# A change to a kernel

A Trainium2 kernel in raw Bass for eight cores. Each change is traced through the code before it is run; then its result is given, and at the end why.

## The inputs

From the reference program:

~~~python
kernel_name = 'mk_seq_preln_d1_jaxref_r8_61cbba'
_drawn_inputs = setup_inputs
def setup_inputs(seed: int=0):
    np.random.seed(seed)
    _w = jnp.asarray
    def _L0_attn_setup():
        import jax, jax.numpy as jnp
        import numpy as np
        B, S, D = (4, 256, 128)
        H, K = (16, 64)
        EPS = 0.001
        key = jax.random.key(seed)
        ks = jax.random.split(key, 11)
        s = 0.02
        return {'x': jax.random.normal(ks[0], (B, S, D), jnp.float32), 'Wq': jax.random.normal(ks[1], (D, H, K), jnp.float32) * s, 'bq': jnp.zeros((H, K), jnp.float32), 'Wk': jax.random.normal(ks[2], (D, H, K), jnp.float32) * s, 'bk': jnp.zeros((H, K), jnp.float32), 'Wv': jax.random.normal(ks[3], (D, H, K), jnp.float32) * s, 'bv': jnp.zeros((H, K), jnp.float32), 'Wo': jax.random.normal(ks[4], (H, K, D), jnp.float32) * s, 'bo': jnp.zeros((D,), jnp.float32), 'gamma': jnp.ones((D,), jnp.float32), 'beta': jnp.zeros((D,), jnp.float32)}
    _L0_attn_in = _L0_attn_setup()
    def _L0_ffn_setup():
        import jax, jax.numpy as jnp
        import numpy as np
        B, S, D = (4, 256, 128)
        EXP = 4
        H = EXP * D
        E = 8
        TOP_K = 2
        key = jax.random.key(seed)
        ks = jax.random.split(key, 8)
        scale1 = 1.0 / np.sqrt(D)
        scale2 = 1.0 / np.sqrt(H)
        x = jax.random.normal(ks[0], (B, S, D), dtype=jnp.float32)
        W1 = jax.random.uniform(ks[1], (E, D, H), jnp.float32, -scale1, scale1)
        b1 = jax.random.uniform(ks[2], (E, H), jnp.float32, -scale1, scale1)
        W2 = jax.random.uniform(ks[3], (E, H, D), jnp.float32, -scale2, scale2)
        b2 = jax.random.uniform(ks[4], (E, D), jnp.float32, -scale2, scale2)
        Wr = jax.random.uniform(ks[5], (D, E), jnp.float32, -scale1, scale1)
        br = jax.random.uniform(ks[6], (E,), jnp.float32, -scale1, scale1)
        return {'input_emb': x, 'W1': W1, 'b1': b1, 'W2': W2, 'b2': b2, 'Wr': Wr, 'br': br}
    _L0_ffn_in = _L0_ffn_setup()
    _d = {'L0_attn_x': _L0_attn_in['x'], 'L0_attn_Wq': _L0_attn_in['Wq'], 'L0_attn_bq': _L0_attn_in['bq'], 'L0_attn_Wk': _L0_attn_in['Wk'], 'L0_attn_bk': _L0_attn_in['bk'], 'L0_attn_Wv': _L0_attn_in['Wv'], 'L0_attn_bv': _L0_attn_in['bv'], 'L0_attn_Wo': _L0_attn_in['Wo'], 'L0_attn_bo': _L0_attn_in['bo'], 'L0_attn_gamma': _L0_attn_in['gamma'], 'L0_attn_beta': _L0_attn_in['beta'], 'L0_ffn_W1': _L0_ffn_in['W1'], 'L0_ffn_b1': _L0_ffn_in['b1'], 'L0_ffn_W2': _L0_ffn_in['W2'], 'L0_ffn_b2': _L0_ffn_in['b2'], 'L0_ffn_Wr': _L0_ffn_in['Wr'], 'L0_ffn_br': _L0_ffn_in['br']}
    _x0 = _d['L0_attn_x']
    _d['L0_attn_x'] = jax.random.normal(jax.random.fold_in(jax.random.key(seed), 1), (4, 1024, 128), dtype=_x0.dtype)
    del _x0
    return _d
def setup_inputs(seed=0):
    import zlib
    import numpy as np
    out = dict(_drawn_inputs(seed))
    spreads = {'L0_attn_bq': (0.0, 0.8),
     'L0_attn_bk': (0.0, 0.8),
     'L0_attn_bv': (0.0, 0.1),
     'L0_attn_bo': (0.0, 0.1),
     'L0_attn_gamma': (1.0, 0.2),
     'L0_attn_beta': (0.0, 0.1)}
    factors = {'L0_attn_Wq': 8.0,
     'L0_attn_Wk': 8.0,
     'L0_attn_Wv': 8.0,
     'L0_ffn_b1': 7.641,
     'L0_ffn_b2': 6.454}
    for name, (base, spread) in spreads.items():
        noise = np.random.default_rng([zlib.crc32(name.encode()), seed]).standard_normal(out[name].shape)
        drawn = base * np.exp(spread * noise) if base else spread * noise
        out[name] = jnp.asarray(drawn.astype(out[name].dtype))
    for name, factor in factors.items():
        out[name] = (out[name] * factor).astype(out[name].dtype)
    return out
~~~

## The kernel

This version passes the check below. Parts that the changes do not touch are left out, as marked.

~~~python
from contextlib import ExitStack
import numpy as np
import concourse.bass as bass
from concourse import mybir
ALU = mybir.AluOpType
ACT = mybir.ActivationFunctionType
AX = mybir.AxisListType
F32 = mybir.dt.float32
F16 = mybir.dt.float16
BF16 = mybir.dt.bfloat16
P = 128
CORES = 8
HEADS, HEAD = 16, 64
HK = HEADS * HEAD
EXPERTS, HIDDEN = 8, 512
PAIRS = HEADS // 2
KEYS, QUERIES = 1024, 512
KT, QT = KEYS // P, QUERIES // P
HALF = QUERIES // 2
HT = HALF // P
FC = HIDDEN // P
UNITS = EXPERTS * FC
ATTN_EPS, LN_EPS = 1e-3, 1e-5
SCALE = HEAD ** -0.5
HEADROOM = 8.0
# ... lines 26 to 28 left out
COLS = DUP0 + 4
G0, BETA0, BO0, BR0 = 0, P, 2 * P, 3 * P
ROWS = BR0 + EXPERTS
WF = 2 * P
SLOTS_STAGE = 4
LATE = 9
STEPS = 8
TOTAL = PAIRS * STEPS
LAG = 3
RING = 4
STACKS = 3
SPLIT = PAIRS - 2
def step_parts(g):
    p, s = divmod(g, STEPS)
    if p < SPLIT:
        return p, s // 4, range(2 * (s % 4), 2 * (s % 4) + 2), 0, QUERIES
    half, r = divmod(g - SPLIT * STEPS, STEPS)
    return SPLIT + r // 4, r // 2 % 2, range(4 * (r % 2), 4 * (r % 2) + 4), half * HALF, HALF
def closes(g):
    return step_parts(g)[2][-1] == KT - 1
CLOSING = [g for g in range(TOTAL) if closes(g)]
CLOSED = {(step_parts(g)[0], step_parts(g)[3] // HALF): n + 1 for n, g in enumerate(CLOSING)}
CLOSE_BANK = [6] * (2 * SPLIT) + [6, 5] * 3 + [6, 4]
FIRST_USE = {}
# ... lines 53 to 56 left out
FIRST = [(0, "k0"), (0, "q"), (0, "k1"), (1, "k0"), (1, "k1"), (1, "q"), (0, "v0")]
FIRST_BANK = [2, 3, 6, 7, 2, 3, 6]
BY_BANK6 = (0, "v1")
BY_POOL = FIRST[2:]
# ... lines 61 to 71 left out
CTX_BEHIND, LAST_USE = ("ctx", PAIRS - 1, 0), ("ctx", PAIRS - 1, 1)
PROJ = list(FIRST)
USES = [("proj",) + FIRST[3], ("rows", 0, 0)]
# ... lines 75 to 82 left out
PROJ_AT = {what: i for i, what in enumerate(PROJ)}
LOW_AT = {what: i for i, what in enumerate(what for what in PROJ if what not in BY_POOL)}
ROWS_AT = {what[1:]: i for i, what in enumerate(u for u in USES if u[0] == "rows")}
CTX_AT = {what[1:]: i for i, what in enumerate(u for u in USES if u[0] == "ctx")}
FIRST_MAX, NATURAL_MAX = 8, 6
NATURAL = set(range(NATURAL_MAX)) | set(range(8, 12))
MAX_DONE = [8, 8, 9, 10, 12, 14, 15, 16]
MAX_FASTER = 44
def max_tiles(g):
    def done(i):
        if i < 0:
            return FIRST_MAX
        return MAX_DONE[i] if i < STEPS else min(i + 9 + max(0, min(i - MAX_FASTER, 4)), 8 * PAIRS)
    return range(done(g - 1), done(g))
UNIT, UNIT_BEFORE = {}, {}
_last = {}
def _take(use, unit):
    UNIT[use], UNIT_BEFORE[use] = unit, _last.get(unit)
    _last[unit] = use
# ... lines 102 to 107 left out
def scores_first(g):
    return g == 1
def close_first(g):
    return g >= TOTAL - 4
def low_by_vector(g):
    return (STEPS <= g < MAX_FASTER and g % 4 == 3) or g in (53, 55, 56, 58, 60, 61, 63)
def lows_done(g, by_vector):
    return sum(1 for i in range(g + 1) if low_by_vector(i) == by_vector)
LOADS_BEHIND_ROWS = {STEPS - 2: (1, 2), 2 * STEPS - 3: (3, 4), 3 * STEPS - 3: (5, 6), 4 * STEPS - 3: (7, 8)}
LATE_STEP = {min(4 + 6 * i, 50): i for i in range(LATE)}
WARM = 20
WARM_BETWEEN = 3, 2
HLAG = 6
HBUF = 8
SLOTS = 2 * UNITS
LOGITS, LOGITS_SHIFTED, LOGITS_EXP, ROUTING = (2, 29), (3, 30), (4, 32), (6, 34)
ROUTING_REST, ROUTING_T, B2_TERM = (8, 35), (14, UNITS + 14), (16, UNITS + 16)
CONTEXT_LEFT, PAIR_BEFORE_LAST = {2: TOTAL - 2, 3: TOTAL - 1}, 4
LAST_CTX, LAST_OUT, NORM_B, RESIDUAL_B, NORMALISE_B, X2_B = 5, 8, 11, 17, 22, 25
X2_BANK = (3, 7)
HIGH_A, LOW_B, HIGH_C = 0, 32, 64
STACK_ROWS = HIGH_C + EXPERTS
ROUTING_STACK = HLAG + FC, 36
def hidden_low_by_vector(u):
    return u % 4 == 3
def hidden_lows(u, by_vector):
    return sum(1 for i in range(u + 1) if hidden_low_by_vector(i) == by_vector)
def build_program():
    nc = bass.Bass("TRN2", target_bir_lowering=False)
    dram = {}
    for name, shape in (("x", [P, KT, P]), ("w_first", [P, 3, WF]), ("w_rest", [P, 3, HK - WF]),
                        ("cols", [P, COLS]), ("rows", [1, ROWS]), ("wr", [P, EXPERTS]),
                        ("b2", [EXPERTS, P]), ("late", [LATE, P, HK])):
        dram[name] = nc.dram_tensor(name, shape, F32, kind="ExternalInput").ap()
    out = nc.dram_tensor("out", [P, QT, P], F32, kind="ExternalOutput").ap()
    stack = ExitStack()
    with stack:
        def sb(name, shape, dt):
            return stack.enter_context(nc.sbuf_tensor(name, shape, dt))
        def sem(name):
            return stack.enter_context(nc.semaphore(name))
        psum = stack.enter_context(nc.psum_tensor("psum", [P, 8, 512], F32))
        ident, ident16 = sb("ident", [P, P], F32), sb("ident16", [P, P], F16)
        xb = sb("xb", [P, KT, P], F32)
        xn = sb("xn", [P, KT, P], F32)
        xT_hi, xT_lo = sb("xT_hi", [P, KEYS], F16), sb("xT_lo", [P, KEYS], F16)
        cols = sb("cols_sb", [P, COLS], F32)
        rows = sb("rows_sb", [P, ROWS], F32)
        wr_sb, b2_sb = sb("wr_sb", [P, EXPERTS], F32), sb("b2_sb", [STACK_ROWS, P], F32)
        b2_stack = sb("b2_stack", [STACK_ROWS, P], F16)
        neg_half = sb("neg_half", [P, KT], F32)
        stage = sb("stage", [P, SLOTS_STAGE, HK], F32)
        w_hi, w_lo = sb("w_hi", [P, 3, HK], F16), sb("w_lo", [P, 3, HK], F16)
        late_hi, late_lo = sb("late_hi", [P, LATE, HK], F16), sb("late_lo", [P, LATE, HK], F16)
        st, mv = sb("st", [P, KT, 6], F32), sb("mv", [P, KT, 2], F32)
        var_eps, rstd = sb("var_eps", [P, KT], F32), sb("rstd", [P, KT], F32)
        q_nat, k_nat = sb("q_nat", [P, 2, 2, QUERIES], F16), sb("k_nat", [P, 2, 2, KEYS], F16)
        q_both = sb("q_both", [P, STACKS, 2, 2, QUERIES], F16)
        q_stack, q_max = q_both[:, :, :, 0, :], q_both[:, :, :, 1, :]
        k_stack = sb("k_stack", [P, STACKS, 2, KEYS], F16)
        k_one = sb("k_one", [P, STACKS, 2, KEYS], F16)
        v_ext = sb("v_ext", [P, 2, KT, 2, V1 + 1], F16)
        mcol, mrow = sb("mcol", [P, 2, 2, QT], F32), sb("mrow", [QT, 2, 2, P], F16)
        probs, probs_lo = sb("probs", [P, RING, 2 * 512], F32), sb("probs_lo", [P, RING, 2 * 512], F16)
        rden = sb("rden", [P, 2, QT], F32)
        ctx = sb("ctx", [P, 2, QT, P], F32)
        cT_hi, cT_lo = sb("cT_hi", [P, PAIRS, QUERIES], F16), sb("cT_lo", [P, PAIRS, QUERIES], F16)
        y = sb("y", [P, QT, P], F32)
        st2, mv2 = sb("st2", [P, QT, 6], F32), sb("mv2", [P, 2, QT, 2], F32)
        var_eps2, rstd2 = sb("var_eps2", [P, 2, QT], F32), sb("rstd2", [P, 2, QT], F32)
        x2 = sb("x2", [P, QT, P], F32)
        x2T = sb("x2T", [P, QUERIES], F32)
        x2_hi, x2_lo = sb("x2_hi", [P, QUERIES], F16), sb("x2_lo", [P, QUERIES], F16)
        lg, lg2, ex, rest, wsel, rt = (sb(n, [P, QT, EXPERTS], F32)
                                       for n in ("lg", "lg2", "ex", "rest", "wsel", "rt"))
        top, rs = sb("top", [P, QT, 8], F32), sb("rs", [P, 2, QT], F32)
        rt_stack, rT = sb("rt_stack", [P, QT, STACK_ROWS], F16), sb("rT", [STACK_ROWS, QUERIES], F16)
        h32, h_lo = sb("h32", [P, HBUF, HALF], F32), sb("h_lo", [P, HBUF, HALF], F16)
        def high_half(ap):
            return ap.bitcast(BF16).rearrange("p (n two) -> p n two", two=2)[:, :, 1]
        s_x = [sem(f"x_loaded{i}") for i in range(2)]
        s_w0, s_w0r = sem("pair0_kq_weights_loaded"), sem("other_first_weights_loaded")
        s_table = sem("act_table_used")
        s_w1 = [sem(f"rest_of_{n}_weights_loaded") for n in "kqv"]
        s_cols, s_small = sem("bias_cols_loaded"), sem("small_loaded")
        s_late = [sem(f"late_loaded{i}") for i in range(SLOTS_STAGE)]
        s_ident16, s_b2_clear, s_b2_high, s_b2_low = (sem(n) for n in ("ident16_ready", "b2_cleared", "b2_hi_ready",
                                                                       "b2_lo_ready"))
        s_stack_clear, s_rt_high, s_rt_stack = (sem(n) for n in ("routing_stack_cleared", "routing_hi_ready",
                                                                 "routing_stack_ready"))
        s_ident0, s_ident, s_half = sem("ident_cleared"), sem("ident_ready"), sem("neg_half_ready")
        s_ones, s_one = sem("ones_rows_ready"), sem("ones_columns_ready")
        s_var, s_rstd = sem("ln1_variance"), sem("ln1_rstd")
        s_xn = sem("ln1_tile_done")
        s_xT, s_xTh, s_xTl = sem("xT_in_psum"), sem("xT_hi_ready"), sem("xT_lo_ready")
        s_w0h, s_w0l = sem("w0_hi_ready"), sem("w0_lo_ready")
        s_wh, s_whp, s_wl = sem("w_hi_ready"), sem("w_hi_by_gpsimd"), sem("w_lo_ready")
        s_lwh, s_lwl = sem("late_hi_ready"), sem("late_lo_ready")
        s_bo, s_beta = sem("bo_added"), sem("beta_added")
        s_pj, s_phi, s_plo = sem("projected"), sem("projection_hi"), sem("projection_lo")
        s_c32, s_plp = sem("projection_float32"), sem("projection_lo_by_gpsimd")
        s_kq = [sem(f"stacks_placed{b}") for b in range(STACKS)]
        s_lo1 = [sem(f"second_stacks_placed{b}") for b in range(STACKS)]
# ... lines 211 to 229 left out
        def low_done(what):
            if what in BY_POOL:
                return s_plp, BY_POOL.index(what) + 1
            return s_plo, LOW_AT[what] + 1
        def projection_read(what):
            if what == (0, "k1"):
                return s_c32, 1
            return (s_phi, PROJ_AT[what] + 1) if what in BY_POOL else low_done(what)
        def unit_free(use):
            before = UNIT_BEFORE[use]
            return (s_exp, before[1] + 1) if before[0] == "scores" else (s_red, before[1] + 1)
        def unit_banks(use):
            return psum[:, 2 * UNIT[use]:2 * UNIT[use] + 2, :]
        def chunk32(k):
            return probs[:, 1 + k % 6 // 2, k % 2 * 512:(k % 2 + 1) * 512]
        def bank7_free(use):
            before = USES[USES.index(use) - 1]
            if before[0] == "proj":
                return projection_read(before[1:])
            if before[0] == "rows":
                return s_mr, ROWS_AT[before[1:]] + 1
            return s_ctl, CTX_AT[before[1:]] + 1
        def placed_before(pair):
            return pair // STACKS + 1
        def stacks_placed(pair):
            return s_kq[pair % STACKS], 16 * 8 * placed_before(pair)
        def second_stacks_placed(pair):
            return s_lo1[pair % STACKS], 16 * 2 * placed_before(pair)
        def proj_bank(i):
            if PROJ[i] == BY_BANK6:
                return 6
            return FIRST_BANK[i] if i < len(FIRST) else 7
        WHICH = {"k": 0, "q": 1, "v": 2}
        def ctx_queries(pair, half):
            return slice(0, QUERIES) if pair < SPLIT else slice(HALF * half, HALF * (half + 1))
        FIRST_PART = [(slice(0, 2), slice(P, WF)), (2, slice(0, WF))]
        def pair_bias(pair, piece):
            c = (BQ0 if piece[0] == "q" else BK0) + pair
            return cols[:, c:c + 1]
        def sync_program(sp):
            for i in range(2):
                sp.dma_start(xb[:, QT * i:QT * (i + 1), :], dram["x"][:, QT * i:QT * (i + 1), :]).then_inc(s_x[i], 16)
            sp.dma_start(stage[:, 0:2, 0:P], dram["w_first"][:, 0:2, 0:P]).then_inc(s_w0, 16)
            sp.dma_start(cols[:], dram["cols"]).then_inc(s_cols, 16)
            sp.dma_start(stage[:, 0:2, P:WF], dram["w_first"][:, 0:2, P:WF]).then_inc(s_w0r, 16)
            sp.dma_start(stage[:, 2, 0:WF], dram["w_first"][:, 2, :]).then_inc(s_w0r, 16)
            for n in range(3):
                sp.dma_start(stage[:, n, WF:HK], dram["w_rest"][:, n, :]).then_inc(s_w1[n], 16)
            def load_late(i):
                sp.dma_start(stage[:, (3 + i) % SLOTS_STAGE, :], dram["late"][i]).then_inc(s_late[(3 + i) % SLOTS_STAGE], 16)
# ... lines 280 to 285 left out
            def place_k_high(pair):
                b = pair % STACKS
                sp.wait_ge(s_phi, PROJ_AT[pair, "k1"] + 1)
                for h in range(2):
                    r = slice(h * HEAD, (h + 1) * HEAD)
                    sp.dma_start(k_stack[0:HEAD, b, h, :], k_nat[r, pair % 2, 0, :]).then_inc(s_kq[b], 16)
                    sp.dma_start(k_stack[HEAD:P, b, h, :], k_nat[r, pair % 2, 0, :]).then_inc(s_kq[b], 16)
            def place_k_low(pair):
                b = pair % STACKS
                if pair == 0:
                    sp.wait_ge(*low_done((0, "k0")))
                sp.wait_ge(*low_done((pair, "k1")))
                for h in range(2):
                    sp.dma_start(k_one[0:HEAD, b, h, :],
                                 k_nat[h * HEAD:(h + 1) * HEAD, pair % 2, 1, :]).then_inc(s_lo1[b], 16)
            def place_q_high(pair):
                b = pair % STACKS
                sp.wait_ge(s_phi, PROJ_AT[pair, "q"] + 1)
                for h in range(2):
                    high = q_nat[h * HEAD:(h + 1) * HEAD, pair % 2, 0, :].unsqueeze(1).to_broadcast([HEAD, 2, QUERIES])
                    sp.dma_start(q_both[0:HEAD, b, h, :, :], high).then_inc(s_kq[b], 16)
            def place_q_low(pair):
                b = pair % STACKS
                sp.wait_ge(*low_done((pair, "q")))
                for h in range(2):
                    sp.dma_start(q_stack[HEAD:P, b, h, :],
                                 q_nat[h * HEAD:(h + 1) * HEAD, pair % 2, 1, :]).then_inc(s_kq[b], 16)
# ... lines 313 to 320 left out
            for g in range(TOTAL):
# ... lines 322 to 331 left out
                if g in LOADS_BEHIND_ROWS:
                    sp.wait_ge(s_row[0], 16 * (use[1] + 1))
                    for i in LOADS_BEHIND_ROWS[g]:
                        if i < SLOTS_STAGE:
                            sp.wait_ge(s_wl, i + 2)
                        else:
                            sp.wait_ge(s_lwl, i - SLOTS_STAGE + 1)
                        load_late(i)
            for a in range(2):
                sp.wait_ge(s_cb, EXPERTS * (a + 1))
                sp.dma_start(out[:, HT * a:HT * (a + 1), :], xb[:, HT * a:HT * (a + 1), :]).then_inc(s_out[a], 16)
            for a in range(2):
                sp.wait_ge(s_out[a], 16)
        def project(pe, what):
# ... lines 346 to 358 left out
            else:
                c = slice(512, 1024) if piece[:2] == "k1" else slice(0, 512)
                pe.matmul(psum[:, bank, :], wh, xT_hi[:, c], start=True, stop=False)
                if what == (0, "k0"):
                    pe.wait_ge(s_w0l, 1)
                pe.matmul(psum[:, bank, :], wl, xT_hi[:, c], start=False, stop=False)
                if what in ((0, "k0"), (0, "k1")):
                    pe.wait_ge(s_xTl, 1 + int(piece[1]))
                ins = pe.matmul(psum[:, bank, :], wh, xT_lo[:, c], start=False, stop=True)
            ins.then_inc(s_pj, 1)
        def tensor_program(pe):
            pe.wait_ge(s_ident, 1)
            def keep_warm(n):
                for i in range(n):
                    pe.matmul(psum[:, 5, 0:P], ident[:], ident[:], start=True, stop=True)
            keep_warm(WARM)
            for i in range(2):
                for t in range(QT):
                    pe.wait_ge(s_xn, QT * i + t + 1)
                    ins = pe.transpose(psum[:, i, t * P:(t + 1) * P], xn[:, QT * i + t, :], ident[:])
                ins.then_inc(s_xT, 1)
                keep_warm(WARM_BETWEEN[i])
            def max_tile(m):
                pair, h, t = m // 8, m // 4 % 2, m % 4
                b = pair % STACKS
                if m in NATURAL:
                    pe.wait_ge(s_phi, PROJ_AT[pair, "k1" if pair == 0 else "q"] + 1)
                    r = slice(h * HEAD, (h + 1) * HEAD)
                    q, k = q_nat[r, pair, 0, :], k_nat[r, pair, 0, :]
                else:
                    pe.wait_ge(*stacks_placed(pair))
# ... lines 390 to 396 left out
            def rows_of_max(pair, h):
                pe.wait_ge(s_red, 8 * pair + 4 * h + 4)
                pe.wait_ge(*bank7_free(("rows", pair, h)))
                pe.transpose(psum[0:QT, 7, 0:P], mcol[:, pair % 2, h, :], ident[:]).then_inc(s_mt, 1)
            def transpose_ctx(pair, half, use):
                pe.wait_ge(s_ctx, CLOSED[pair, half])
                pe.wait_ge(*bank7_free(use))
                for t in range(QT) if pair < SPLIT else range(HT * half, HT * (half + 1)):
                    ins = pe.transpose(psum[:, 7, t * P:(t + 1) * P], ctx[:, pair % 2, t, :], ident[:])
                ins.then_inc(s_ct, 1)
# ... lines 407 to 430 left out
            def third_unit_free(pe):
                pe.wait_ge(s_red, 8 * PAIRS)
                pe.wait_ge(s_exp, 1 + max(g for g in range(TOTAL) if UNIT["scores", g] == 2))
# ... lines 434 to 486 left out
            def transpose_x2(a):
                pe.wait_ge(s_x2, a + 1)
                if a == 0:
                    pe.wait_ge(s_exp, TOTAL)
                else:
                    pe.wait_ge(s_ctl, len(CTX_AT))
                for t in range(HT):
                    ins = pe.transpose(psum[:, X2_BANK[a], t * P:(t + 1) * P], x2[:, HT * a + t, :], ident[:])
                ins.then_inc(s_x2t, 1)
            def first_projection(i):
                if i == 0:
                    pe.wait_ge(s_xTh, 1)
                if i == 2:
                    pe.wait_ge(s_xTh, 2)
                if FIRST[i] in ((1, "k0"), (0, "v0")):
                    pe.wait_ge(s_wl, 1 if FIRST[i][0] == 1 else 2)
                if FIRST_BANK[i] in FIRST_BANK[:i]:
                    before = max(j for j in range(i) if FIRST_BANK[j] == FIRST_BANK[i])
                    pe.wait_ge(*projection_read(FIRST[before]))
                project(pe, FIRST[i])
            for i in range(3):
                first_projection(i)
            max_tile(0)
            max_tile(1)
            first_projection(3)
            first_projection(4)
            max_tile(2)
            first_projection(5)
# ... lines 515 to 520 left out
            for g in range(TOTAL + 1):
# ... lines 522 to 524 left out
                if use and use[0] == "proj":
                    if use[1] == 2 and use[2] in ("k0", "q", "v0"):
                        pe.wait_ge(s_wl, 3 + WHICH[use[2][0]])
                    if use[1:] == BY_BANK6:
                        pe.wait_ge(*projection_read((0, "v0")))
# ... lines 530 to 563 left out
            def transpose_routing(a):
                pe.wait_ge(s_rt_stack, a + 1)
                pe.wait_ge(s_ident16, 1)
                for t in range(HT):
                    ins = pe.transpose(psum[0:STACK_ROWS, 6, t * P // 2:(t + 1) * P // 2].bitcast(F16),
                                       rt_stack[:, HT * a + t, :], ident16[:])
                ins.then_inc(s_rtt, 1)
            def b2_term(a):
                pe.wait_ge(s_rts, a + 1)
                pe.wait_ge(s_b2_low, 1)
                for t in range(HT):
                    ins = pe.matmul(psum[:, 6, t * P:(t + 1) * P], rT[:, (HT * a + t) * P:(HT * a + t + 1) * P],
                                    b2_stack[:], start=True, stop=True)
                ins.then_inc(s_b2, 1)
# ... lines 578 to 637 left out
                    transpose_routing(u // UNITS)
                if u in B2_TERM:
                    b2_term(u // UNITS)
                if u >= HLAG:
                    second_product(u - HLAG)
        def scalar_program(act):
            act.wait_ge(s_half, 1)
            nc.scalar.activation(rt[:, 0, :], neg_half[:], ACT.Copy).then_inc(s_table, 1)
            def first_weights_high(part):
                n, c = FIRST_PART[part]
                act.wait_ge(s_w0r, 32)
                nc.scalar.activation(w_hi[:, n, c], stage[:, n, c], ACT.Copy).then_inc(s_wh, 1)
            def x_high(i):
                act.wait_ge(s_xT, i + 1)
                nc.scalar.activation(xT_hi[:, i * 512:(i + 1) * 512], psum[:, i, :], ACT.Copy).then_inc(s_xTh, 1)
            def projection_high(what):
                i = PROJ_AT[what]
                pair, piece = what
                act.wait_ge(s_pj, i + 1)
                src = psum[:, proj_bank(i), :]
                bias = None
                if piece[0] != "v":
                    bias = pair_bias(pair, piece)
                if what == (0, "k1"):
                    nc.scalar.activation(k_nat[:, 0, 0, 512:1024], src, ACT.Identity, bias=bias).then_inc(s_phi, 1)
                    nc.scalar.activation(chunk32(0), src, ACT.Identity, bias=bias).then_inc(s_c32, 1)
                    return
                if what in BY_POOL:
                    k = BY_POOL.index(what)
                    if bias is None:
                        nc.scalar.activation(chunk32(k), src, ACT.Copy).then_inc(s_c32, 1)
                    else:
                        nc.scalar.activation(chunk32(k), src, ACT.Identity, bias=bias).then_inc(s_c32, 1)
                if piece[0] == "v":
                    c = int(piece[1])
                    if pair >= 2:
                        last = max(g for g in range(TOTAL) if step_parts(g)[0] == pair - 2)
                        act.wait_ge(s_pv, last + 1)
                    nc.scalar.activation(v_ext[:, pair % 2, 4 * c:4 * c + 4, :, 0:HEAD],
                                         src.rearrange("p (t h k) -> p t h k", t=4, h=2), ACT.Copy).then_inc(s_phi, 1)
                    return
                if pair >= 2:
                    act.wait_ge(*stacks_placed(pair - 2))
                if (pair, piece) == (2, "k0"):
                    act.wait_ge(s_mx, NATURAL_MAX)
                if (pair, piece) == (3, "k0"):
                    act.wait_ge(s_mx, 12)
                if piece == "q":
                    nc.scalar.activation(q_nat[:, pair % 2, 0, :], src, ACT.Identity, bias=bias).then_inc(s_phi, 1)
                else:
                    c = int(piece[1])
                    nc.scalar.activation(k_nat[:, pair % 2, 0, c * 512:(c + 1) * 512], src, ACT.Identity,
                                         bias=bias).then_inc(s_phi, 1)
            def rows_of_max(pair, h):
                i = ROWS_AT[pair, h]
                act.wait_ge(s_mt, i + 1)
                if pair >= 2:
                    act.wait_ge(s_row[h], 16 * (pair - 1))
                nc.scalar.activation(mrow[:, pair % 2, h, :], psum[0:QT, 7, 0:P], ACT.Copy,
                                     bias=HEADROOM / SCALE, scale=-1.0).then_inc(s_mr, 1)
                act.wait_ge(s_mr, i + 1)
                act.dma_start(q_max[HEAD:HEAD + 1, pair % STACKS, h, :], mrow[:, pair % 2, h, :]).then_inc(s_row[h], 16)
            def ctx_high(pair, half):
                q = ctx_queries(pair, half)
                act.wait_ge(s_ct, CTX_AT[pair, half] + 1)
                nc.scalar.activation(cT_hi[:, pair, q], psum[:, 7, q], ACT.Identity,
                                     bias=cols[:, BV0 + pair:BV0 + pair + 1]).then_inc(s_cth, 1)
            act.wait_ge(s_w0, 16)
            nc.scalar.activation(w_hi[:, 0:2, 0:P], stage[:, 0:2, 0:P], ACT.Copy).then_inc(s_w0h, 1)
            x_high(0)
            first_weights_high(0)
            x_high(1)
            first_weights_high(1)
            act.wait_ge(s_cols, 16)
            for i in range(6):
                projection_high(FIRST[i])
            rows_of_max(0, 0)
            projection_high(FIRST[6])
            def read_bank7(use):
                if use and use[0] == "proj":
                    projection_high(use[1:])
                elif use and use[0] == "rows":
                    rows_of_max(use[1], use[2])
                elif use and use[0] == "ctx":
                    ctx_high(use[1], use[2])
            for g in range(TOTAL):
                use = through_bank7(g)
                if not scores_first(g) and use != CTX_BEHIND:
                    read_bank7(use)
                act.wait_ge(s_S, g + 1)
                if g >= RING:
                    act.wait_ge(s_pv, g - RING + 1)
                elif g > 0:
                    act.wait_ge(s_plp, min(2 * g, len(BY_POOL)))
                nc.scalar.activation(probs[:, g % RING, :],
                                     unit_banks(("scores", g)).rearrange("p a b -> p (a b)"),
                                     ACT.Exp, scale=SCALE).then_inc(s_exp, 1)
                if scores_first(g) or use == CTX_BEHIND:
                    read_bank7(use)
                if g in LATE_STEP:
                    i = LATE_STEP[g]
                    act.wait_ge(s_late[(3 + i) % SLOTS_STAGE], 16 * (i // SLOTS_STAGE + 1))
                    nc.scalar.activation(late_hi[:, i, :], stage[:, (3 + i) % SLOTS_STAGE, :], ACT.Copy).then_inc(s_lwh, 1)
            def x2_high(a):
                act.wait_ge(s_x2t, a + 1)
                q = slice(a * HALF, (a + 1) * HALF)
                nc.scalar.activation(x2_hi[:, q], psum[:, X2_BANK[a], 0:HALF], ACT.Copy).then_inc(s_x2h, 1)
            def x2_full(a):
                q = slice(a * HALF, (a + 1) * HALF)
                act.wait_ge(s_x2l, a + 1)
                nc.scalar.activation(x2T[:, q], psum[:, X2_BANK[a], 0:HALF], ACT.Copy).then_inc(s_x2f, 1)
            def logits_exp(a):
                act.wait_ge(s_lgr, a + 1)
                tt = slice(HT * a, HT * (a + 1))
                nc.scalar.activation(ex[:, tt, :], lg2[:, tt, :], ACT.Exp).then_inc(s_le, 1)
            def routing_copy(a):
                act.wait_ge(s_rtt, a + 1)
                nc.scalar.activation(rT[:, a * HALF:(a + 1) * HALF], psum[0:STACK_ROWS, 6, 0:HALF // 2].bitcast(F16),
                                     ACT.Copy).then_inc(s_rts, 1)
# ... lines 757 to 759 left out
            for u in range(SLOTS):
                act.wait_ge(s_h, u + 1)
                if u >= HBUF:
                    act.wait_ge(s_w2, u - HBUF + 1)
                s = u % UNITS
                nc.scalar.activation(h32[:, u % HBUF, :], psum[:, u % 3, 0:HALF], ACT.Relu,
                                     bias=cols[:, B10 + s:B10 + s + 1]).then_inc(s_h32, 1)
                if u == LOGITS_EXP[0]:
                    logits_exp(0)
# ... lines 769 to 777 left out
        def gpsimd_program(pool):
            nc.gpsimd.memset(ident[:], 0.0).then_inc(s_ident0, 1)
            nc.gpsimd.memset(neg_half[:], -0.5).then_inc(s_half, 1)
            pool.wait_ge(s_ident0, 1)
            nc.gpsimd.affine_select(out=ident[:], in_=ident[:], compare_op=ALU.not_equal, fill=1.0, base=0,
                                    pattern=[[-1, P]], channel_multiplier=1).then_inc(s_ident, 1)
            pool.wait_ge(s_half, 1)
            pool.wait_ge(s_ident, 1)
            two_ones = float(np.array([1, 1], np.float16).view(np.float32)[0])
            for b in range(STACKS):
                nc.gpsimd.memset(k_one[HEAD:HEAD + 1, b, :, :].rearrange("p h k -> p (h k)").bitcast(F32),
                                 two_ones).then_inc(s_ones, 1)
            pool.wait_ge(s_ones, STACKS)
            def first_root(i):
                pool.wait_ge(s_var, i + 1)
                tt = slice(QT * i, QT * (i + 1))
                nc.gpsimd.tensor_tensor(rstd[:, tt], var_eps[:, tt], neg_half[:, tt], ALU.pow).then_inc(s_rstd, 1)
            def weights_high(n):
                pool.wait_ge(s_w1[n], 16)
                nc.gpsimd.tensor_copy(w_hi[:, n, WF:HK], stage[:, n, WF:HK]).then_inc(s_whp, 1)
            def first_weights_low(part):
                n, c = FIRST_PART[part]
                pool.wait_ge(s_wh, part + 1)
                nc.gpsimd.tensor_tensor(w_lo[:, n, c], stage[:, n, c], w_hi[:, n, c], ALU.subtract).then_inc(s_wl, 1)
            def weights_low(n):
                c = slice(WF, HK)
                pool.wait_ge(s_whp, 1 + n)
                nc.gpsimd.tensor_tensor(w_lo[:, n, c], stage[:, n, c], w_hi[:, n, c], ALU.subtract).then_inc(s_wl, 1)
            def projection_low(what):
                k = BY_POOL.index(what)
                pair, piece = what
                pool.wait_ge(s_c32, k + 1)
                pool.wait_ge(s_phi, PROJ_AT[what] + 1)
                if piece[0] == "v":
                    c = int(piece[1])
                    ve = v_ext[:, pair % 2, 4 * c:4 * c + 4, :, :]
                    nc.gpsimd.tensor_tensor(ve[:, :, :, HEAD + 1:V1],
                                            chunk32(k).rearrange("p (t h k) -> p t h k", t=4, h=2),
                                            ve[:, :, :, 0:HEAD], ALU.subtract).then_inc(s_plp, 1)
                    return
                nat, o = (q_nat[:, pair % 2], 0) if piece == "q" else (k_nat[:, pair % 2], int(piece[1]) * 512)
                nc.gpsimd.tensor_tensor(nat[:, 1, o:o + 512], chunk32(k), nat[:, 0, o:o + 512],
                                        ALU.subtract).then_inc(s_plp, 1)
            first_root(0)
            first_root(1)
            pool.wait_ge(s_w0l, 1)
            for part in range(2):
                first_weights_low(part)
            weights_high(0)
            weights_low(0)
            for what in BY_POOL[:4]:
                projection_low(what)
            weights_high(1)
            weights_low(1)
            projection_low(BY_POOL[4])
            def add_rows():
                pool.wait_ge(s_small, 80)
                nc.gpsimd.tensor_copy(ident16[:], ident[:]).then_inc(s_ident16, 1)
                nc.gpsimd.tensor_copy(b2_stack[:], b2_sb[:]).then_inc(s_b2_high, 1)
                pool.wait_ge(s_ident16, 1)
                pool.wait_ge(s_b2_high, 1)
                c = slice(HIGH_C, HIGH_C + EXPERTS)
                nc.gpsimd.tensor_tensor(b2_stack[c, :], b2_sb[c, :], b2_stack[c, :], ALU.subtract).then_inc(s_b2_low, 1)
                pool.wait_ge(s_b2_low, 1)
                pool.wait_ge(s_xT, 2)
                pool.wait_ge(s_xn, QT)
                own = slice(0, QT)
                nc.gpsimd.tensor_tensor(xn[:, own, :], xn[:, own, :],
                                        rows[:, BO0:BO0 + P].unsqueeze(1).to_broadcast([P, QT, P]), ALU.add).then_inc(s_bo, 1)
                nc.gpsimd.tensor_tensor(xb[:, own, :], xb[:, own, :],
                                        rows[:, BETA0:BETA0 + P].unsqueeze(1).to_broadcast([P, QT, P]),
                                        ALU.add).then_inc(s_beta, 1)
            def root(a, which):
                pool.wait_ge(s_v2, 2 * a + which + 1)
                tt = slice(HT * a, HT * (a + 1))
                nc.gpsimd.tensor_tensor(rstd2[:, which, tt], var_eps2[:, which, tt], neg_half[:, tt],
                                        ALU.pow).then_inc(s_r2, 1)
            for g in range(TOTAL):
# ... lines 856 to 859 left out
                if g == TOTAL - 2:
                    root(0, 1)
                    pool.wait_ge(s_x2, 1)
                if not low_by_vector(g):
                    pool.wait_ge(s_exp, g + 1)
                    p = probs[:, g % RING, :]
                    nc.gpsimd.tensor_tensor(probs_lo[:, g % RING, :], p, high_half(p), ALU.subtract).then_inc(s_lop, 1)
                if g == STEPS - 2:
                    weights_high(2)
                    weights_low(2)
                if g in LATE_STEP:
                    i = LATE_STEP[g]
                    pool.wait_ge(s_lwh, i + 1)
                    nc.gpsimd.tensor_tensor(late_lo[:, i, :], stage[:, (3 + i) % SLOTS_STAGE, :], late_hi[:, i, :],
                                            ALU.subtract).then_inc(s_lwl, 1)
            for u in range(SLOTS):
# ... lines 876 to 879 left out
                if not hidden_low_by_vector(u):
                    pool.wait_ge(s_h32, u + 1)
                    h = h32[:, u % HBUF, :]
                    nc.gpsimd.tensor_tensor(h_lo[:, u % HBUF, :], h, high_half(h), ALU.subtract).then_inc(s_hlp, 1)
        def vector_program(dve):
            links = [0]
            def link(ins):
                links[0] += 1
                ins.then_inc(s_ch, 1)
                dve.wait_ge(s_ch, links[0])
            def variance(tiles, st_, mv_, ve, eps):
                for t in tiles:
                    ins = nc.vector.bn_aggr(mv_[:, t, :], st_[:, t, :])
                link(ins)
                tt = slice(tiles[0], tiles[-1] + 1)
                return nc.vector.tensor_scalar(ve[:, tt], mv_[:, tt, 1], eps, None, ALU.add)
            nc.vector.memset(v_ext[:, :, :, :, HEAD:HEAD + 1], 1.0).then_inc(s_one, 1)
            nc.vector.memset(b2_sb[:], 0.0).then_inc(s_b2_clear, 1)
            nc.vector.memset(rt_stack[:], 0.0).then_inc(s_stack_clear, 1)
            def statistics(i):
                tiles = range(QT * i, QT * (i + 1))
                dve.wait_ge(s_x[i], 16)
                for t in tiles:
                    ins = nc.vector.bn_stats(st[:, t, :], xb[:, t, :])
                link(ins)
                variance(tiles, st, mv, var_eps, LN_EPS).then_inc(s_var, 1)
            def normalise(i):
                dve.wait_ge(s_rstd, i + 1)
                for t in range(QT * i, QT * (i + 1)):
                    nc.vector.tensor_scalar(xn[:, t, :], xb[:, t, :], mv[:, t, 0:1], rstd[:, t:t + 1],
                                            ALU.subtract, ALU.mult).then_inc(s_xn, 1)
            def x_low(i):
                dve.wait_ge(s_xTh, i + 1)
                c = slice(i * 512, (i + 1) * 512)
                nc.vector.tensor_tensor(xT_lo[:, c], psum[:, i, :], xT_hi[:, c], ALU.subtract).then_inc(s_xTl, 1)
            def projection_low(what):
                i = PROJ_AT[what]
                pair, piece = what
                dve.wait_ge(s_phi, i + 1)
                src = psum[:, proj_bank(i), :]
                if piece[0] == "v":
                    c = int(piece[1])
                    ve = v_ext[:, pair % 2, 4 * c:4 * c + 4, :, :]
                    nc.vector.tensor_tensor(ve[:, :, :, HEAD + 1:V1], src.rearrange("p (t h k) -> p t h k", t=4, h=2),
                                            ve[:, :, :, 0:HEAD], ALU.subtract).then_inc(s_plo, 1)
                    return
                if pair >= 2:
                    dve.wait_ge(*(stacks_placed if piece == "q" else second_stacks_placed)(pair - 2))
                if piece == "q":
                    hi, lo, bias = q_nat[:, pair % 2, 0, :], q_nat[:, pair % 2, 1, :], pair_bias(pair, piece)
                else:
                    o = slice(int(piece[1]) * 512, (int(piece[1]) + 1) * 512)
                    hi, lo, bias = k_nat[:, pair % 2, 0, o], k_nat[:, pair % 2, 1, o], pair_bias(pair, piece)
                nc.vector.scalar_tensor_tensor(lo, src, bias, hi, ALU.add, ALU.subtract).then_inc(s_plo, 1)
            def reduce_tile(m):
                pair, h, t = m // 8, m // 4 % 2, m % 4
                dve.wait_ge(s_mx, m + 1)
                if t == 0 and pair >= 2:
                    dve.wait_ge(s_mt, ROWS_AT[pair - 2, h] + 1)
                nc.vector.reduce_max(mcol[:, pair % 2, h, t:t + 1], unit_banks(("max", m)), AX.XY).then_inc(s_red, 1)
            def ctx_low(pair, half):
                q = ctx_queries(pair, half)
                dve.wait_ge(s_cth, CTX_AT[pair, half] + 1)
                nc.vector.scalar_tensor_tensor(cT_lo[:, pair, q], psum[:, 7, q], cols[:, BV0 + pair:BV0 + pair + 1],
                                               cT_hi[:, pair, q], ALU.add, ALU.subtract).then_inc(s_ctl, 1)
            def close_context(g):
# ... lines 946 to 952 left out
                nc.vector.reciprocal(rden[:, n % 2, 0:nt], ps[:, :, HEAD]).then_inc(s_rc, 1)
                dve.wait_ge(s_rc, n + 1)
                t0 = q0 // P
                nc.vector.tensor_tensor(ctx[:, pair % 2, t0:t0 + nt, h * HEAD:(h + 1) * HEAD], ps[:, :, 0:HEAD],
                                        rden[:, n % 2, 0:nt].unsqueeze(2).to_broadcast([P, nt, HEAD]),
                                        ALU.mult).then_inc(s_ctx, 1)
            def probs_low(g):
                dve.wait_ge(s_exp, g + 1)
                p = probs[:, g % RING, :]
                nc.vector.tensor_tensor(probs_lo[:, g % RING, :], p, high_half(p), ALU.subtract).then_inc(s_lod, 1)
            statistics(0)
            statistics(1)
            normalise(0)
            normalise(1)
            dve.wait_ge(s_w0h, 1)
            nc.vector.tensor_tensor(w_lo[:, 0:2, 0:P], stage[:, 0:2, 0:P], w_hi[:, 0:2, 0:P],
                                    ALU.subtract).then_inc(s_w0l, 1)
            x_low(0)
            x_low(1)
            dve.wait_ge(s_cols, 16)
            for i in range(2):
                projection_low(FIRST[i])
            for m in range(FIRST_MAX):
                reduce_tile(m)
            def attention_step(g):
                if g > 0:
                    for m in max_tiles(g - 1):
                        reduce_tile(m)
                use = through_bank7(g)
                if use and use[0] == "proj":
# ... lines 983 to 996 left out
            def attn_norm(a):
# ... lines 998 to 1000 left out
                nc.vector.tensor_tensor(y[:, tt, :], psum[:, 4 + a, 0:HALF].rearrange("p (t d) -> p t d", t=HT),
                                        xn[:, tt, :], ALU.add).then_inc(s_y, 1)
                dve.wait_ge(s_y, a + 1)
                for t in range(HT * a, HT * (a + 1)):
# ... lines 1005 to 1025 left out
            def normalise2(a):
                dve.wait_ge(s_r2, 2 * a + 2)
                for t in range(HT * a, HT * (a + 1)):
                    ins = nc.vector.tensor_scalar(x2[:, t, :], xb[:, t, :], mv2[:, 1, t, 0:1], rstd2[:, 1, t:t + 1],
                                                  ALU.subtract, ALU.mult)
                ins.then_inc(s_x2, 1)
            def x2_low(a):
                dve.wait_ge(s_x2h, a + 1)
                q = slice(a * HALF, (a + 1) * HALF)
                nc.vector.tensor_tensor(x2_lo[:, q], psum[:, X2_BANK[a], 0:HALF], x2_hi[:, q],
                                        ALU.subtract).then_inc(s_x2l, 1)
# ... lines 1037 to 1047 left out
            def routing(a):
                tiles = range(HT * a, HT * (a + 1))
                dve.wait_ge(s_le, a + 1)
                for t in tiles:
                    ins = nc.vector.max(top[:, t, :], ex[:, t, :])
                link(ins)
            def routing_rest(a):
# ... lines 1055 to 1065 left out
                nc.vector.tensor_tensor(rt[:, tt, :], wsel[:, tt, :], rs[:, 1, tt].unsqueeze(2).to_broadcast(wide),
                                        ALU.mult).then_inc(s_rt, 1)
            def routing_stack(a):
                tt = slice(HT * a, HT * (a + 1))
                dve.wait_ge(s_stack_clear, 1)
                dve.wait_ge(s_rt, a + 1)
                high = rt_stack[:, tt, HIGH_A:HIGH_A + EXPERTS]
                nc.vector.tensor_copy(rt_stack[:, tt, HIGH_C:HIGH_C + EXPERTS], rt[:, tt, :])
                nc.vector.tensor_copy(high, rt[:, tt, :]).then_inc(s_rt_high, 1)
                dve.wait_ge(s_rt_high, a + 1)
                nc.vector.tensor_tensor(rt_stack[:, tt, LOW_B:LOW_B + EXPERTS], rt[:, tt, :], high,
                                        ALU.subtract).then_inc(s_rt_stack, 1)
            def add_b2(a):
                tt = slice(HT * a, HT * (a + 1))
                dve.wait_ge(s_b2, a + 1)
                dve.wait_ge(s_cb, EXPERTS * a + 2)
                nc.vector.tensor_tensor(xb[:, tt, :], psum[:, 6, 0:HALF].rearrange("p (t d) -> p t d", t=HT),
                                        xb[:, tt, :], ALU.add).then_inc(s_acc, 1)
            def add_expert(ge):
                a, e = divmod(ge, EXPERTS)
# ... lines 1086 to 1097 left out
            def hidden_low(u):
                dve.wait_ge(s_h32, u + 1)
                h = h32[:, u % HBUF, :]
                nc.vector.tensor_tensor(h_lo[:, u % HBUF, :], h, high_half(h), ALU.subtract).then_inc(s_hlv, 1)
# ... lines 1102 to 1144 left out
        with nc.Block() as block:
            @block.sync
            def _(sp):
                sync_program(sp)
            @block.scalar
            def _(act):
                scalar_program(act)
            @block.gpsimd
            def _(pool):
                gpsimd_program(pool)
            @block.tensor
            def _(pe):
                tensor_program(pe)
            @block.vector
            def _(dve):
                vector_program(dve)
    return nc
def kernel(L0_attn_x, L0_attn_Wq, L0_attn_bq, L0_attn_Wk, L0_attn_bk, L0_attn_Wv, L0_attn_bv, L0_attn_Wo,
# ... lines 1163 to 1165 left out
    def columns(b):
        return np.asarray(b).reshape(-1, P).T
# ... lines 1168 to 1171 left out
    twice = [np.tile(np.asarray(b)[h], 2)[:, None] for b in (L0_attn_bk, L0_attn_bq) for h in range(2)]
# ... lines 1173 to 1189 left out
~~~

## The check

Each version is built for the chip and then run in the instruction-level simulator with its race detector on. The run must end, and the outputs must be finite and agree with the reference within bounds. A version can fail by a data race, a semaphore race, a deadlock, NaN or inf, wrong values, a read of memory that it has not written, or a refusal by the build. The simulator fills memory that was never written with NaN and refuses most reads of bytes that still belong to an earlier tile.

## Change 1, to the kernel above

~~~diff
--- before.py
+++ after.py
@@ -125,6 +125,7 @@
 CONTEXT_LEFT, PAIR_BEFORE_LAST = {2: TOTAL - 2, 3: TOTAL - 1}, 4
 LAST_CTX, LAST_OUT, NORM_B, RESIDUAL_B, NORMALISE_B, X2_B = 5, 8, 11, 17, 22, 25
 X2_BANK = (3, 7)
+BY_SCALAR = (range(0, QT), range(KT - 2, KT))
 HIGH_A, LOW_B, HIGH_C = 0, 32, 64
 STACK_ROWS = HIGH_C + EXPERTS
 ROUTING_STACK = HLAG + FC, 36
@@ -161,6 +162,7 @@
         late_hi, late_lo = sb("late_hi", [P, LATE, HK], F16), sb("late_lo", [P, LATE, HK], F16)
         st, mv = sb("st", [P, KT, 6], F32), sb("mv", [P, KT, 2], F32)
         var_eps, rstd = sb("var_eps", [P, KT], F32), sb("rstd", [P, KT], F32)
+        shift = sb("shift", [P, KT], F32)
         q_nat, k_nat = sb("q_nat", [P, 2, 2, QUERIES], F16), sb("k_nat", [P, 2, 2, KEYS], F16)
         q_both = sb("q_both", [P, STACKS, 2, 2, QUERIES], F16)
         q_stack, q_max = q_both[:, :, :, 0, :], q_both[:, :, :, 1, :]
@@ -195,6 +197,7 @@
                                                                        "b2_lo_ready"))
         s_stack_clear, s_rt_high, s_rt_stack = (sem(n) for n in ("routing_stack_cleared", "routing_hi_ready",
                                                                  "routing_stack_ready"))
+        s_shift, s_xn_act = sem("shift_ready"), sem("tokens_by_scalar")
         s_ident0, s_ident, s_half = sem("ident_cleared"), sem("ident_ready"), sem("neg_half_ready")
         s_ones, s_one = sem("ones_rows_ready"), sem("ones_columns_ready")
         s_var, s_rstd = sem("ln1_variance"), sem("ln1_rstd")
@@ -374,7 +377,12 @@
             keep_warm(WARM)
             for i in range(2):
                 for t in range(QT):
-                    pe.wait_ge(s_xn, QT * i + t + 1)
+                    tile = QT * i + t
+                    by_scalar = [n for part in BY_SCALAR for n in part]
+                    if tile in by_scalar:
+                        pe.wait_ge(s_xn_act, 1 + by_scalar.index(tile))
+                    else:
+                        pe.wait_ge(s_xn, tile - QT + 1)
                     ins = pe.transpose(psum[:, i, t * P:(t + 1) * P], xn[:, QT * i + t, :], ident[:])
                 ins.then_inc(s_xT, 1)
                 keep_warm(WARM_BETWEEN[i])
@@ -647,6 +655,13 @@
                 n, c = FIRST_PART[part]
                 act.wait_ge(s_w0r, 32)
                 nc.scalar.activation(w_hi[:, n, c], stage[:, n, c], ACT.Copy).then_inc(s_wh, 1)
+            def normalise_by_scalar(i):
+                act.wait_ge(s_x[i], 16)
+                act.wait_ge(s_rstd, i + 1)
+                act.wait_ge(s_shift, i + 1)
+                for t in BY_SCALAR[i]:
+                    nc.scalar.activation(xn[:, t, :], xb[:, t, :], ACT.Identity, bias=shift[:, t:t + 1],
+                                         scale=rstd[:, t:t + 1]).then_inc(s_xn_act, 1)
             def x_high(i):
                 act.wait_ge(s_xT, i + 1)
                 nc.scalar.activation(xT_hi[:, i * 512:(i + 1) * 512], psum[:, i, :], ACT.Copy).then_inc(s_xTh, 1)
@@ -704,12 +719,16 @@
                                      bias=cols[:, BV0 + pair:BV0 + pair + 1]).then_inc(s_cth, 1)
             act.wait_ge(s_w0, 16)
             nc.scalar.activation(w_hi[:, 0:2, 0:P], stage[:, 0:2, 0:P], ACT.Copy).then_inc(s_w0h, 1)
+            normalise_by_scalar(0)
+            first_weights_high(0)
             x_high(0)
-            first_weights_high(0)
+            normalise_by_scalar(1)
             x_high(1)
+            act.wait_ge(s_cols, 16)
+            for i in range(3):
+                projection_high(FIRST[i])
             first_weights_high(1)
-            act.wait_ge(s_cols, 16)
-            for i in range(6):
+            for i in range(3, 6):
                 projection_high(FIRST[i])
             rows_of_max(0, 0)
             projection_high(FIRST[6])
@@ -792,6 +811,11 @@
                 pool.wait_ge(s_var, i + 1)
                 tt = slice(QT * i, QT * (i + 1))
                 nc.gpsimd.tensor_tensor(rstd[:, tt], var_eps[:, tt], neg_half[:, tt], ALU.pow).then_inc(s_rstd, 1)
+            def first_shift(i):
+                pool.wait_ge(s_rstd, i + 1)
+                tt = slice(QT * i, QT * (i + 1))
+                nc.gpsimd.scalar_tensor_tensor(shift[:, tt], mv[:, tt, 0], -1.0, rstd[:, tt], ALU.mult,
+                                               ALU.mult).then_inc(s_shift, 1)
             def weights_high(n):
                 pool.wait_ge(s_w1[n], 16)
                 nc.gpsimd.tensor_copy(w_hi[:, n, WF:HK], stage[:, n, WF:HK]).then_inc(s_whp, 1)
@@ -818,13 +842,13 @@
                 nat, o = (q_nat[:, pair % 2], 0) if piece == "q" else (k_nat[:, pair % 2], int(piece[1]) * 512)
                 nc.gpsimd.tensor_tensor(nat[:, 1, o:o + 512], chunk32(k), nat[:, 0, o:o + 512],
                                         ALU.subtract).then_inc(s_plp, 1)
-            first_root(0)
-            first_root(1)
-            pool.wait_ge(s_w0l, 1)
-            for part in range(2):
-                first_weights_low(part)
+            for i in range(2):
+                first_root(i)
+                first_shift(i)
+            first_weights_low(0)
             weights_high(0)
             weights_low(0)
+            first_weights_low(1)
             for what in BY_POOL[:4]:
                 projection_low(what)
             weights_high(1)
@@ -840,7 +864,7 @@
                 nc.gpsimd.tensor_tensor(b2_stack[c, :], b2_sb[c, :], b2_stack[c, :], ALU.subtract).then_inc(s_b2_low, 1)
                 pool.wait_ge(s_b2_low, 1)
                 pool.wait_ge(s_xT, 2)
-                pool.wait_ge(s_xn, QT)
+                pool.wait_ge(s_xn_act, QT)
                 own = slice(0, QT)
                 nc.gpsimd.tensor_tensor(xn[:, own, :], xn[:, own, :],
                                         rows[:, BO0:BO0 + P].unsqueeze(1).to_broadcast([P, QT, P]), ALU.add).then_inc(s_bo, 1)
@@ -903,9 +927,9 @@
                     ins = nc.vector.bn_stats(st[:, t, :], xb[:, t, :])
                 link(ins)
                 variance(tiles, st, mv, var_eps, LN_EPS).then_inc(s_var, 1)
-            def normalise(i):
-                dve.wait_ge(s_rstd, i + 1)
-                for t in range(QT * i, QT * (i + 1)):
+            def normalise():
+                dve.wait_ge(s_rstd, 2)
+                for t in range(QT, BY_SCALAR[1][0]):
                     nc.vector.tensor_scalar(xn[:, t, :], xb[:, t, :], mv[:, t, 0:1], rstd[:, t:t + 1],
                                             ALU.subtract, ALU.mult).then_inc(s_xn, 1)
             def x_low(i):
@@ -962,11 +986,10 @@
                 nc.vector.tensor_tensor(probs_lo[:, g % RING, :], p, high_half(p), ALU.subtract).then_inc(s_lod, 1)
             statistics(0)
             statistics(1)
-            normalise(0)
-            normalise(1)
             dve.wait_ge(s_w0h, 1)
             nc.vector.tensor_tensor(w_lo[:, 0:2, 0:P], stage[:, 0:2, 0:P], w_hi[:, 0:2, 0:P],
                                     ALU.subtract).then_inc(s_w0l, 1)
+            normalise()
             x_low(0)
             x_low(1)
             dve.wait_ge(s_cols, 16)
~~~

### Trace

1. The hunks, in order.
- `BY_SCALAR = (range(0, QT), range(KT - 2, KT))`: tiles 0..3 and 6..7.
- New SBUF `shift`, [P, 8] F32, which is 32 bytes per partition.
- New semaphores `s_shift` and `s_xn_act`.
- PE: the transpose waits on `xn` split between `s_xn_act` and `s_xn`.
- ACT: new `normalise_by_scalar(i)` reads `xb`, `shift`, `rstd` and writes `xn`.
- ACT order: `first_weights_high(0)` before `x_high(0)`; `first_weights_high(1)` after three `projection_high` calls.
- Pool: new `first_shift(i)` reads `mv`, `rstd` and writes `shift`.
- Pool order: the `s_w0l` wait is removed; `first_weights_low(1)` moves behind `weights_low(0)`. Both increment `s_wl`.
- Pool `add_rows`: `s_xn` QT becomes `s_xn_act` QT.
- DVE: `normalise()` covers only `range(QT, BY_SCALAR[1][0])` = 4, 5, and comes after the first `w_lo`.

2. PE transposes. `by_scalar` is [0,1,2,3,6,7]. Tiles 0..3 wait `s_xn_act` 1..4. Tiles 4 and 5 wait `s_xn` 4-4+1 = 1 and 2. Tiles 6 and 7 have indices 4 and 5, so they wait `s_xn_act` 5 and 6. ACT increments once per tile in that same order, and DVE increments `s_xn` twice. Each wait names the writer of its tile.

3. Operands of the new ACT instruction. `bias=shift[:, t:t + 1]` and `scale=rstd[:, t:t + 1]` are [128,1] pointers; the Trainium skill's ScalarE page allows both for scale and bias. `shift` is -mean·rstd, so xb·rstd + shift equals (xb - mean)·rstd. Are the bytes written in time? ACT waits `s_x[i]`, `s_rstd` i+1 and `s_shift` i+1, covering the load and both Pool writes.

4. The Pool `first_shift`. It reads `mv[:, tt, 0]`, written by `bn_aggr`. DVE waits for that through `link(ins)` before the variance instruction that raises `s_var`, and Pool waited on `s_var` in `first_root(i)`. `rstd` is its own result, behind `pool.wait_ge(s_rstd, i + 1)`. All operands are SBUF, [128,4], with an immediate -1.0. The Trainium skill does not list this op for GpSimd; nothing printed speaks against it.

5. Can the new orders deadlock? ACT: `s_w0h`, then tiles 0..3 (needs DVE `statistics(0)` and Pool), then `s_w0r`, then `x_high(0)` (needs PE `s_xT` 1, hence `s_xn_act` 4, already issued). DVE: the statistics, then `s_w0h`, then `normalise()` on `s_rstd` 2, then `x_low(0)` on `s_xTh` 1. Tiles 6 and 7 on ACT need only `s_rstd` 2 and `s_shift` 2. `x_high(1)` needs `s_xT` 2, which needs `s_xn` 2 and `s_xn_act` 6, both ahead. `projection_high(FIRST[0..2])` needs `s_pj` 3; PE's first three projections wait on `s_xTh`, `s_w0l` and `s_xTl`, in no printed line on `s_wl`. Then `first_weights_high(1)` gives `s_wh` 2 to Pool, while `(1, "k0")` needs only `s_wl` 1. No cycle appears.

6. `add_rows`. Pool writes `xn` and `xb` tiles 0..3 in place. `s_xn_act` ≥ 4 means ACT finished writing those `xn` tiles and reading those `xb` tiles; `s_xT` 2 covers the transposes. DVE's reads of these `xb` tiles lie before `s_var`. That is covered.

7. The removed `pool.wait_ge(s_w0l, 1)`. `first_weights_low(0)` touches `c = slice(P, WF)` of slots 0 and 1, while DVE's part is `0:P`: disjoint. Does the reload of `stage` slot 0 lose its order behind DVE's read? `load_late(1)` at g = 6 also waits on `s_row[0]`. That follows ACT's `s_mt`, hence PE, which waited `s_w0l` in `project`. The order survives by that path.

8. The meaning of `s_wl` counts.
Before: 1 = `first_weights_low(0)`, 2 = `first_weights_low(1)`, 3, 4, 5 = `weights_low(0)`, `(1)`, `(2)`.
After: 1 = `first_weights_low(0)`, 2 = `weights_low(0)`, 3 = `first_weights_low(1)`, 4 and 5 as before.
The consumers:
- `(1, "k0")` waits 1 and reads slot 0, columns P:WF: right.
- Pair 2 `k0`, `q`, `v0` wait 3, 4, 5: each still covers its slot.
- `load_late(i)` for i = 1, 2, 3 waits 3, 4, 5 for slots 0, 1, 2: each still covers them.
- `(0, "v0")` waits `pe.wait_ge(s_wl, 1 if FIRST[i][0] == 1 else 2)`, which is 2.

9. What does `(0, "v0")` need? `FIRST_PART[1] = (2, slice(0, WF))` is the v weights of pairs 0 and 1. Their low half is written by `first_weights_low(1)`, now the third increment. Count 2 shows only that `w_lo[:, 0, WF:HK]` is done. PE may therefore pass with `w_lo[:, 2, 0:WF]` not yet written, or being written.

10. Does another wait before `(0, "v0")` order PE behind that Pool write? In `first_projection(6)`, bank 6 was last used by `(0, "k1")`, so `projection_read` gives `s_c32` 1: an ACT increment issued before `first_weights_high(1)`, so it proves nothing about Pool's third low half. Banks 2 and 3 wait on `s_plo` 1 and 2 from DVE, whose `projection_low` waits only on `s_phi`. `bank7_free(("rows", 0, 0))` gives `s_phi` 4, after `first_weights_high(1)` on ACT: that covers `w_hi` where it precedes, but not the Pool subtraction.

11. What follows `first_weights_low(1)` on Pool? The `s_plp` increments. Who waits on them? Among others, SP in `place_k_low(0)` through `low_done((0, "k1"))`, leading to `s_lo1[0]`, and ACT in the exp loop at g > 0. ACT reads `FIRST[6]` before that loop. Natural maximum tiles 0..5 wait on `s_phi`. Tiles 6 and 7 wait on `s_kq[0]`, which the k and q high copies and the q low copies raise. An indirect order could arise only if `first_projection(6)` stands behind tile 6 and SP issues `place_k_low(0)` before its last `s_kq` copy. Lines 313–320 and 515–520 are left out, so that chain is not established; no printed wait gives one.

12. Is the race only theoretical? Pool's `weights_high(0)` waits for a separate load, `s_w1[0]`, and `weights_low(0)` processes 768 columns, after which `first_weights_low(1)` starts once `s_wh` is 2. PE may often arrive later, so the values may come out right. The detector looks for ordering, though, and an unlucky schedule would read unwritten bytes.

13. Weighing: the normalisation split, shift and in-place additions hold. The reordered `s_wl` increments leave the literal 2 for `(0, "v0")` one short. The expected first failure is a data race between Pool's write of `w_lo[:, 2, 0:WF]` and the PE weight read. A read of unwritten memory is the second candidate, and a pass through an unseen chain the remaining one.

Verdict before the run: it fails with a data race (chance of passing: 8 in 100).

### Result

The version was refused by the build.

~~~text
ValueError: I-872: Engine Pool is invalid for TensorScalarPtr instruction. Must be DVE. A scalar_tensor_tensor runs only on the Vector engine (DVE), and the compiler refuses the program. Use nc.vector.scalar_tensor_tensor
  line 1175, in build_program: @block.gpsimd
  line 1177, in _: gpsimd_program(pool)
  line 847, in gpsimd_program: first_shift(i)
  line 817, in first_shift: nc.gpsimd.scalar_tensor_tensor(shift[:, tt], mv[:, tt, 0], -1.0, rstd[:, tt], ALU.mult,
~~~

## Trying a fix

The build refuses `nc.gpsimd.scalar_tensor_tensor` in `first_shift`, called from `gpsimd_program`: the TensorScalarPtr instruction must run on DVE. The change added that call on Pool, and step 4 passed it. A repair can supply -mean·rstd in `shift` from the Vector engine, behind `s_rstd`, with `s_shift` still raised once per half. DVE writes `mv` itself, behind `link(ins)`, so placing both shifts right after `statistics(1)` needs only the `s_rstd` wait. The refusal came before any run, so the slip of steps 8 to 10 stays: `first_weights_low(1)` is now increment 3 of `s_wl`, while `(0, "v0")` waits for 2. It has to wait for 3. The other printed `s_wl` counts still cover their slots.

~~~diff
--- before.py
+++ after.py
@@ -508,5 +508,5 @@
                     pe.wait_ge(s_xTh, 2)
                 if FIRST[i] in ((1, "k0"), (0, "v0")):
-                    pe.wait_ge(s_wl, 1 if FIRST[i][0] == 1 else 2)
+                    pe.wait_ge(s_wl, 1 if FIRST[i][0] == 1 else 3)
                 if FIRST_BANK[i] in FIRST_BANK[:i]:
                     before = max(j for j in range(i) if FIRST_BANK[j] == FIRST_BANK[i])
@@ -812,9 +812,4 @@
                 tt = slice(QT * i, QT * (i + 1))
                 nc.gpsimd.tensor_tensor(rstd[:, tt], var_eps[:, tt], neg_half[:, tt], ALU.pow).then_inc(s_rstd, 1)
-            def first_shift(i):
-                pool.wait_ge(s_rstd, i + 1)
-                tt = slice(QT * i, QT * (i + 1))
-                nc.gpsimd.scalar_tensor_tensor(shift[:, tt], mv[:, tt, 0], -1.0, rstd[:, tt], ALU.mult,
-                                               ALU.mult).then_inc(s_shift, 1)
             def weights_high(n):
                 pool.wait_ge(s_w1[n], 16)
@@ -845,5 +840,4 @@
             for i in range(2):
                 first_root(i)
-                first_shift(i)
             first_weights_low(0)
             weights_high(0)
@@ -928,4 +922,9 @@
                 link(ins)
                 variance(tiles, st, mv, var_eps, LN_EPS).then_inc(s_var, 1)
+            def first_shift(i):
+                dve.wait_ge(s_rstd, i + 1)
+                tt = slice(QT * i, QT * (i + 1))
+                nc.vector.scalar_tensor_tensor(shift[:, tt], mv[:, tt, 0], -1.0, rstd[:, tt], ALU.mult,
+                                               ALU.mult).then_inc(s_shift, 1)
             def normalise():
                 dve.wait_ge(s_rstd, 2)
@@ -987,4 +986,6 @@
             statistics(0)
             statistics(1)
+            first_shift(0)
+            first_shift(1)
             dve.wait_ge(s_w0h, 1)
             nc.vector.tensor_tensor(w_lo[:, 0:2, 0:P], stage[:, 0:2, 0:P], w_hi[:, 0:2, 0:P],
~~~

The refused instruction moves to an engine that already runs this operation, with the same operands. Pool raises `s_rstd` 1 and 2 from `s_var` alone, which DVE raises before the shifts, so no cycle arises. `s_wl` 3 needs `s_wh` 2, which ACT raises after `FIRST[2]`, ahead of `FIRST[6]` on PE. The remaining risk is a left-out line that leaned on the old normalisation order, or on the dropped `s_w0l` wait; it looks small. Chance of passing: 86 in 100.

The patched version passed the check.

The pass confirms that the build accepts the operation on DVE and that the moved shift and the wait for 3 together satisfy the check; the patched version was not run on a chip. The patch cures the refusal. It gives up the shift on Pool: `first_shift(0)` now stands behind `statistics(1)`, and could stand before it, where its wait for `s_rstd` would hold `statistics(1)` back. The wait for 3 was not tested alone, so no run proves the race it closes.

## Why change 1 failed

The message states the deciding rule: a `scalar_tensor_tensor` runs only on the Vector engine. The refusal depends on the pairing of engine and instruction alone; shapes, memories and waits play no part. Before the change every printed use stood under `nc.vector`. For `s_wl`, a literal count names a write only while the order of increments stays, and the change reordered them.

On a chip. The build refuses this version, so no program exists and nothing reaches a chip.

The trace in hindsight. Step 4 went wrong. It met the deciding line, wrote "nothing printed speaks against it", and closed on that absence. It assumed that an operation legal on one engine is legal on another. The printed code gave a warning: every `scalar_tensor_tensor` in the printed original stands under `nc.vector`, in the Vector `projection_low` and `ctx_low`, while the printed Pool compute instructions are `memset`, `affine_select`, `tensor_copy` and `tensor_tensor`. A first use on an engine deserved to rank as a build risk, ahead of anything that appears at run time.

Steps 8 and 9 recounted `s_wl` correctly, third increment against a wait for 2. The build refused the version before a race could show, and the patched version already waits for 3, so no run shown confirms the race or rules it out. Step 13 ranked it first and did not list a refusal among the candidates.

To carry over. When a change puts an instruction on an engine where the printed kernel never issues it, treat its legality there as open and weigh a refusal by the build before any race in the same version, since the build comes before the run.
